# Attention block with token mixing, convolution and expert-weighted low-rank output

A Trainium2 kernel in raw Bass, and a series of changes to it. Each change is traced through the code, then its result is given.

The kernel processes 2048 tokens as `GROUPS` = 8 groups of `GT` = 256, and its pipelined loop overlaps the front half of group g (mixing, key/value, query, softmax) with the back half of group g-1 (attention output, convolution, expert coefficients, low-rank output). Operands are split into a `HI` and a `LO` part, written by different instructions, and `split_mm` forms each such product from three PE matmuls into PSUM. SP issues most loads, stores and key spreads, ACT makes most `HI` parts and exponentials, while DVE and Pool make `LO` parts and the softmax steps. The 20 weight chunks pass through five staging slots, two of which lie in `x1`. Counting semaphores alone order the engines, and most waits name the running count for their group or weight.

## The inputs

The reference program's inputs, by name, type and shape:

~~~text
x: float32 [64, 32, 512]
cond_128: float32 [64, 128]
fside_S_0: float32 [32]
L0_cond_W0: float32 [128, 128]
L0_cond_b0: float32 [128]
L0_cond_W1: float32 [128, 128]
L0_cond_b1: float32 [128]
L0_cond_W2: float32 [128, 8]
L0_cond_b2: float32 [8]
L0_cond_weight: float32 [8, 32, 32, 1]
L0_cond_bias_k: float32 [8, 32]
L0_attn_Wq: float32 [512, 512]
L0_attn_Wkv: float32 [512, 32]
L0_attn_Wo: float32 [512, 512]
L0_cond2_weight: float32 [32, 8, 9]
L0_cond2_c_weight: float32 [32, 128]
L0_ffn_W_org: float32 [512, 512]
L0_ffn_lora_down: float32 [8, 512, 64]
L0_ffn_lora_up: float32 [8, 64, 512]
L0_ffn_lora_keys: float32 [8, 128]
L0_ffn_Wq: float32 [128, 512]
~~~

## The kernel

This version passes the check below. Parts that the changes do not touch are left out, as marked.

~~~python
import concourse.bass as bass
from concourse import mybir
from contextlib import ExitStack
F32 = mybir.dt.float32
F32R = mybir.dt.float32r
ALU = mybir.AluOpType
ACT = mybir.ActivationFunctionType
AX = mybir.AxisListType
P = 128
BATCH, SEQ, DIM = 64, 32, 512
TOK = BATCH * SEQ
GROUPS = 8
GT = TOK // GROUPS
GB = GT // SEQ
NQ = GT // P
PH = DIM // P
HEADS, HD = 32, 16
HC = P // HD
PAIRS = GB // 2
EXPERTS, RANK = 8, 64
MIX = 8
HI, LO = 0, 1
START = dict(sel=128, qmask=16, condT=64, w0=128, w1=128, w2=8, b0=1, b1=1, b2=8, bank_bias=128, bank_w=256, kdiag=8,
             cwT=128, fside=1)
KEEP = dict(alibi=256, kvscale=1, quad=4, lane=4, even=1, odd=1, keysT=8, wq2=512, ones=128, ident=128)
def columns(pack):
    at, out = 0, {}
    for name, n in pack.items():
        out[name] = (at, at + n)
        at += n
    return out, at
START_AT, START_N = columns(START)
KEEP_AT, KEEP_N = columns(KEEP)
WEIGHTS = ["wq", "wo", "wd", "worg", "wu"]
def build(nc, x_d, start_d, keep_d, kvc_d, w_d, swap_d, out_d):
    ctx = ExitStack()
    with ctx:
        def sb(name, shape, dt=F32):
            return ctx.enter_context(nc.sbuf_tensor(name, shape, dt))
        def sem(name):
            return ctx.enter_context(nc.semaphore(name))
        W = {n: sb(n, [P, 2, PH, DIM], F32R) for n in WEIGHTS}
# ... lines 43 to 76 left out
        def st(name):
            a, b = START_AT[name]
            return start[:, a:b]
        def kp(name):
            a, b = KEEP_AT[name]
            return keep[:, a:b]
        def q_half(s, k):
            return q_x[:, s, :].rearrange("p (b c s) -> p b c s", b=GB, c=PH)[:, :, 2 * k:2 * k + 2, :]
        def av_part(half, q):
            return avbank[q][0:64].rearrange("p a (b h s) -> p (a b) h s", b=2, h=HC)[:, :, 4 * half:4 * half + 4]
        def o_part(s, half, q):
            return o_h[64 * half:64 * half + 64, s, :, q * P:(q + 1) * P].rearrange("p h (s b) -> p b h s", b=4)
        def yt_view(q):
            return ytbank[q].rearrange("p (b t o) -> p b t o", b=4, t=PH)
        def y_part(s, q):
            return c1_y[:, s, :, q * P:(q + 1) * P].rearrange("p t (o b) -> p b t o", b=4)
# ... lines 93 to 97 left out
        def pb(name, banks=1):
            return ctx.enter_context(nc.psum_tensor(name, [P, banks, DIM], F32))
# ... lines 100 to 141 left out
        NW = len(WEIGHTS) * PH
        SLOTS = 5
        def stage(n):
            u = n % SLOTS
            return staging[:, u, :] if u < 3 else x1[:, u - 3, :]
        NB4 = BATCH // 4
        CO = 9
        block = ctx.enter_context(nc.Block())
        @block.sync
        def _(sp):
            sp.dma_start(start[:, 0:START_N], start_d).then_inc(start_in, 16)
            def load_weight(n):
                if n >= SLOTS:
                    sp.wait_ge(w_hi, n - SLOTS + 1)
                    sp.wait_ge(w_lo, n - SLOTS + 1)
                name, c = WEIGHTS[n // PH], n % PH
                sp.dma_start(stage(n), w_d[name][:, c * DIM:(c + 1) * DIM]).then_inc(stage_in[n % SLOTS], 16)
            def spread_k(g, heads):
                sp.wait_ge(kv_hi, g + 1)
                sp.wait_ge(kv_lo, g + 1)
                for h in heads:
                    src = 32 * (h % 4)
                    sp.dma_start(kdiag[HD * h:HD * (h + 1), :, h, :].bitcast(F32),
                                 kv_hl[src:src + HD, :, :].bitcast(F32)).then_inc(k_spread, 16)
            def load_x(g):
                sp.dma_start(xin[:].rearrange("p (q c) -> p q c", q=NQ),
                             x_g[:, bass.ds(g, 1)].squeeze(1)).then_inc(x_in, 16)
            def load_x1(g, q):
                sp.dma_start(x1[:, q, :], x_g[:, bass.ds(g, 1), q].squeeze(1)).then_inc(x1_in[q], 16)
            def by_phase(b, g=None):
                for q in range(NQ):
                    sp.wait_ge(x1_add, NQ * b + q + 1)
                    sp.dma_start(swap_rows[q], x1[:, q, :].rearrange("p (t j) -> p t j", t=PH)).then_inc(swap_out[q], 16)
                for q in range(NQ):
                    sp.wait_ge(swap_out[q], 16 * (b + 1))
                    sp.dma_start(xin[:, q * DIM:(q + 1) * DIM], swap_cols[q]).then_inc(xph_in[q], 16)
                    if g is not None:
                        spread_k(g, range(1) if q == 0 else range(1, HC))
            def store(b, last):
                for q in range(NQ):
                    sp.wait_ge(out_add, NQ * b + q + 1)
                    sp.dma_start(out_g[:, bass.ds(b, 1), q].squeeze(1), x1[:, q, :]).then_inc(out_done[q], 16)
                for q in range(NQ):
                    sp.wait_ge(out_done[q], 16 * (b + 1))
                    if not last:
                        load_x1(b + 1, q)
            for n in range(17):
                load_weight(n)
            sp.wait_ge(x_hi, 1)
            sp.wait_ge(x_lo, NQ)
            load_x(1)
            sp.wait_ge(zeroed, 3)
            spread_k(0, range(HC))
            for n in range(17, NW):
                load_weight(n)
            sp.wait_ge(w_hi, NW)
            sp.wait_ge(w_lo, NW)
            for q in range(NQ):
                load_x1(0, q)
            with sp.Fori(1, GROUPS - 1) as g:
                by_phase(g - 1, g)
                sp.wait_ge(xph_hi, NQ * g)
                sp.wait_ge(xph_lo, NQ * g)
                load_x(g + 1)
                store(g - 1, False)
            by_phase(GROUPS - 2, GROUPS - 1)
            store(GROUPS - 2, False)
            by_phase(GROUPS - 1)
            store(GROUPS - 1, True)
        @block.tensor
        def _(pe):
            def split_mm(out, a_hi, a_lo, b_hi, b_lo, first, last):
                pe.matmul(out, a_hi, b_hi, start=first, stop=False)
                pe.matmul(out, a_hi, b_lo, start=False, stop=False)
                return pe.matmul(out, a_lo, b_hi, start=False, stop=last)
            pe.wait_ge(start_in, 16)
            pe.matmul(small[:, 0:BATCH], st("w0"), st("condT"), start=True, stop=True).then_inc(mlp_mm, 1)
            pe.matmul(sc[0][:, 0:BATCH], st("cwT"), st("condT"), start=True, stop=True).then_inc(ctx_mm, 1)
            pe.wait_ge(mlp_act, 1)
            pe.matmul(small[:, 0:BATCH], st("w1"), hmlp[:, 0, :], start=True, stop=True).then_inc(mlp_mm, 1)
            pe.wait_ge(mlp_act, 2)
            pe.matmul(small[0:BATCH, 0:MIX], hmlp[:, 1, :], st("w2"), start=True, stop=True).then_inc(mlp_mm, 1)
            pe.wait_ge(mixs_dve, 7)
            pe.matmul(small[:, 0:NB4 * MIX], st("sel")[0:BATCH, :], diag_att[0:BATCH, :],
                      start=True, stop=True).then_inc(mlp_mm, 1)
            def agg_part(c):
                pe.wait_ge(agg_outer, c + 1)
                if c == 0:
                    pe.wait_ge(keep_in, 16)
                    pe.wait_ge(ctx_done, 1)
                if c >= 2:
                    pe.wait_ge(agg_done, c - 1)
                pe.matmul(sc[c % 2], ones, aggb[:, c * DIM:(c + 1) * DIM], start=True, stop=True).then_inc(agg_mm, 1)
            def mix(g):
                pe.wait_ge(x_hi, g + 1)
                pe.wait_ge(x_lo, NQ * (g + 1))
                pe.wait_ge(mix_ready, g + 1)
                for k in range(2):
                    for t in range(2 * k, 2 * k + 2):
                        for q in range(NQ):
                            at = (t % 2) * GT + q * P
                            xs = [q_x[:, s, q * DIM + t * P:q * DIM + (t + 1) * P] for s in (HI, LO)]
                            ms = [mixd[:, s, q].rearrange("p a b -> p (a b)") for s in (HI, LO)]
                            mm = split_mm(feat[k][:, at:at + P], xs[HI], xs[LO], ms[HI], ms[LO], True, True)
                    mm.then_inc(c1_mm, 1)
            def kv_and_q(g):
                pe.wait_ge(kvc_hi, 1)
                pe.wait_ge(kvc_lo, 1)
                for t in range(PH):
                    if t % 2 == 0:
                        pe.wait_ge(c1_hi, 2 * g + t // 2 + 1)
                        pe.wait_ge(c1_lo, 2 * g + t // 2 + 1)
                    ws = [wkv[:, s, t].rearrange("p r n -> p (r n)") for s in (HI, LO)]
                    mm = split_mm(small[:, 0:GT], ws[HI], ws[LO], c1_y[:, HI, t, :], c1_y[:, LO, t, :],
                                  t == 0, t == PH - 1)
                mm.then_inc(kv_mm, 1)
                pe.wait_ge(w_hi, PH)
                pe.wait_ge(w_lo, PH)
                for c in range(PH):
                    for t in range(PH):
                        ws = [W["wq"][:, s, t, c * P:(c + 1) * P] for s in (HI, LO)]
                        at = (c % 2) * GT
                        mm = split_mm(feat[c // 2][:, at:at + GT], ws[HI], ws[LO],
                                      c1_y[:, HI, t, :], c1_y[:, LO, t, :], t == 0, t == PH - 1)
                    if c % 2:
                        mm.then_inc(q_mm, 1)
# ... lines 268 to 314 left out
            def transpose_y(b, q, with_front):
                pe.wait_ge(y_t, NQ * b + q + 1)
                if q == 0 and with_front:
                    pe.wait_ge(q_lo, 2 * (b + 1) + 2)
                for m in range(4):
                    mm = pe.transpose(ytbank[q][:, m * P:(m + 1) * P], tmp[:, q, m * P:(m + 1) * P], kp("ident"))
                mm.then_inc(yt_mm, 1)
            def coef_query(b):
                pe.wait_ge(y_sum, NQ * (b + 1))
                for t in range(PH):
                    mm = pe.matmul(small[:, 0:GB], kp("wq2")[:, t * P:(t + 1) * P], ysum[:, t, :],
                                   start=(t == 0), stop=(t == PH - 1))
                mm.then_inc(co_mm, 1)
            def coef_scores(b):
                pe.wait_ge(co_dve, CO * b + 2)
                pe.matmul(small[:, 64:64 + GB * EXPERTS], ones, co[:, 1, :], start=True, stop=True)\
                  .then_inc(co_mm, 1)
# ... lines 332 to 343 left out
            def base(b, q):
                if q == 0:
                    pe.wait_ge(w_hi, 4 * PH)
                    pe.wait_ge(w_lo, 4 * PH)
                pe.wait_ge(y_hi, NQ * b + q + 1)
                pe.wait_ge(y_lo, NQ * b + q + 1)
                for t in range(PH):
                    ys = [c1_y[:, s, t, q * P:(q + 1) * P] for s in (HI, LO)]
                    split_mm(row[q], ys[HI], ys[LO], W["worg"][:, HI, t, :], W["worg"][:, LO, t, :],
                             t == 0, False)
            def lora_up(b):
                pe.wait_ge(w_hi, 5 * PH)
                pe.wait_ge(w_lo, 5 * PH)
                for k in range(2):
                    pe.wait_ge(h_hi, 2 * b + k + 1)
                    pe.wait_ge(h_lo, 2 * b + k + 1)
                    for q in range(NQ):
                        for e in (2 * k, 2 * k + 1):
                            hs = [o_h[:, s, e, q * P:(q + 1) * P] for s in (HI, LO)]
                            mm = split_mm(row[q], hs[HI], hs[LO], W["wu"][:, HI, e, :], W["wu"][:, LO, e, :],
                                          False, e == PH - 1)
                        if k == 1:
                            mm.then_inc(out_mm, 1)
            mix(0)
            agg_part(0)
            kv_and_q(0)
            for c in range(1, 4):
                agg_part(c)
            pe.wait_ge(zeroed, 3)
            pe.wait_ge(agg_done, 4)
            for p in range(PAIRS):
                scores(0, p)
            with pe.Fori(1, GROUPS) as g:
                attend(g - 1, 0)
                mix(g)
                attend(g - 1, 1)
                out_proj(g - 1)
                kv_and_q(g)
                conv(g - 1, True)
                transpose_y(g - 1, 0, True)
                scores(g, 0)
                transpose_y(g - 1, 1, True)
                scores(g, 1)
# ... lines 387 to 410 left out
        def _(act):
            def copy(out, in_):
                return act.activation(out, in_, ACT.Copy)
            act.dma_start(xin[:].rearrange("p (q c) -> p q c", q=NQ), x_g[:, 0]).then_inc(x_in, 16)
            act.dma_start(tmp[:, 0, :], kvc_d).then_inc(kvc_in, 16)
            act.dma_start(keep[:], keep_d).then_inc(keep_in, 16)
            def split_weight(n):
                act.wait_ge(stage_in[n % SLOTS], 16 * (n // SLOTS + 1))
                copy(W[WEIGHTS[n // PH]][:, HI, n % PH, :], stage(n)).then_inc(w_hi, 1)
            def x_split(g):
                act.wait_ge(x_in, 16 * (g + 1))
                copy(q_x[:, HI, :], xin[:]).then_inc(x_hi, 1)
            def aggb_copy(c):
                act.wait_ge(agg_mm, c + 1)
                copy(aggb[:, c * DIM:(c + 1) * DIM], sc[c % 2]).then_inc(agg_done, 1)
            def c1_split(g):
                for k in range(2):
                    act.wait_ge(c1_t, 2 * g + k + 1)
                    copy(c1_y[:, HI, 2 * k:2 * k + 2, :].rearrange("p a b -> p (a b)"),
                         tmp[:, k, :]).then_inc(c1_hi, 1)
            def kv_split(g):
                act.wait_ge(kv_t, g + 1)
                copy(kv_hl[:, HI, :], kvt).then_inc(kv_hi, 1)
            def q_split(g, k):
                act.wait_ge(q_mm, 2 * g + k + 1)
                copy(q_half(HI, k), feat[k].rearrange("p (c b s) -> p b c s", c=2, b=GB)).then_inc(q_hi, 1)
            def exp(g, p):
                act.wait_ge(s_sub, PAIRS * g + p + 1)
                act.activation(soft[:, p % 3, :], soft[:, p % 3, :], ACT.Exp).then_inc(s_exp, 1)
            def probs_split(g, p):
                act.wait_ge(s_tr, PAIRS * g + p + 1)
                copy(probsT[:, HI, 2 * p:2 * p + 2].rearrange("p a b c -> p (a b c)"),
                     soft[:, 3 + p % 2, :]).then_inc(p_hi, 1)
            def o_split(b):
                for q in range(NQ):
                    act.wait_ge(av_mm, NQ * b + q + 1)
                    for half in range(2):
                        copy(o_part(HI, half, q), av_part(half, q)).then_inc(o_hi, 1)
            def xph_split(b, q):
                act.wait_ge(xph_in[q], 16 * (b + 1))
                copy(xphase[:, HI, 4 * q:4 * q + 4, 1:P + 1],
                     xin[:, q * DIM:(q + 1) * DIM].rearrange("p (b j) -> p b j", b=4)).then_inc(xph_hi, 1)
            def y_split(b, q):
                act.wait_ge(yt_mm, NQ * b + q + 1)
                copy(y_part(HI, q), yt_view(q)).then_inc(y_hi, 1)
            def coef_exp(b):
                act.wait_ge(co_dve, CO * b + 4)
                act.activation(co[:, 3, :], co[:, 2, :], ACT.Exp,
                               scale=1.0 / (SEQ * 128.0 ** 0.5)).then_inc(co_exp, 1)
            def h_split(b, k):
                act.wait_ge(h_t, 2 * b + k + 1)
                copy(o_h[:, HI, 2 * k:2 * k + 2, :].rearrange("p a b -> p (a b)"),
                     tmp[:, k, :]).then_inc(h_hi, 1)
            def front_and_back(g, last):
                b = g - 1
                o_split(b)
                c1_split(g)
                kv_split(g)
                q_split(g, 0)
                xph_split(b, 0)
                q_split(g, 1)
                xph_split(b, 1)
                y_split(b, 0)
                y_split(b, 1)
                exp(g, 0)
                exp(g, 1)
                exp(g, 2)
                probs_split(g, 0)
                coef_exp(b)
                probs_split(g, 1)
                exp(g, 3)
                h_split(b, 0)
                h_split(b, 1)
                if not last:
                    x_split(g + 1)
                probs_split(g, 2)
                probs_split(g, 3)
            act.wait_ge(mlp_mm, 1)
            act.activation(hmlp[:, 0, :], small[:, 0:BATCH], ACT.Gelu, bias=st("b0")).then_inc(mlp_act, 1)
            act.wait_ge(kvc_in, 16)
            copy(wkv[:, HI], kv_in.unsqueeze(2).to_broadcast((P, PH, 4, 2 * HD)))
            copy(wconv[:, HI].rearrange("p a b -> p (a b)"), tmp[:, 0, 128:512]).then_inc(kvc_hi, 1)
            act.wait_ge(mlp_mm, 2)
            act.activation(hmlp[:, 1, :], small[:, 0:BATCH], ACT.Gelu, bias=st("b1")).then_inc(mlp_act, 1)
            split_weight(0)
            split_weight(1)
            x_split(0)
            split_weight(2)
            act.wait_ge(mixs_dve, 3)
            act.activation(mixs[0:BATCH, 8:8 + MIX], mixs[0:BATCH, 0:MIX], ACT.Exp).then_inc(mixs_exp, 1)
            for n in range(3, 9):
                split_weight(n)
            aggb_copy(0)
            c1_split(0)
            for n in range(9, 12):
                split_weight(n)
            kv_split(0)
            q_split(0, 0)
            q_split(0, 1)
            for c in range(1, 4):
                aggb_copy(c)
            for n in range(12, 17):
                split_weight(n)
            exp(0, 0)
            exp(0, 1)
            act.wait_ge(s_mm, PAIRS)
            x_split(1)
            exp(0, 2)
            probs_split(0, 0)
            exp(0, 3)
            probs_split(0, 1)
            probs_split(0, 2)
            probs_split(0, 3)
            for n in range(17, NW):
                split_weight(n)
            with act.Fori(1, GROUPS - 1) as g:
                front_and_back(g, False)
# ... lines 528 to 538 left out
        def _(pool):
            def lo_of(out, whole, hi):
                return pool.tensor_tensor(out, whole, hi.bitcast(F32), ALU.subtract)
            pool.memset(kdiag[:].bitcast(F32).rearrange("p a b c -> p (a b c)"), 0.0).then_inc(zeroed, 1)
            pool.memset(vdiag[:].bitcast(F32).rearrange("p s b z c d -> p (s b z c d)"), 0.0).then_inc(zeroed, 1)
            pool.memset(xphase[:, :, :, 0:P + 2:P + 1].bitcast(F32), 0.0).then_inc(zeroed, 1)
            def split_weight(n):
                pool.wait_ge(w_hi, n + 1)
                pool.wait_ge(w_lo, n)
                w = W[WEIGHTS[n // PH]]
                lo_of(w[:, LO, n % PH, :], stage(n), w[:, HI, n % PH, :]).then_inc(w_lo, 1)
            def x_split(g):
                pool.wait_ge(x_hi, g + 1)
                for q in range(NQ):
                    sl = slice(q * DIM, (q + 1) * DIM)
                    lo_of(q_x[:, LO, sl], xin[:, sl], q_x[:, HI, sl]).then_inc(x_lo, 1)
            def mix_product(g):
                for q in range(NQ):
                    last = pool.tensor_tensor(
                        soft[:, 1, q * 256:(q + 1) * 256].rearrange("p (o k) -> p o k", k=MIX),
                        mix_att[:, bass.ds(NQ * g + q, 1), :].to_broadcast((P, SEQ, MIX)),
                        keep_bank[:].rearrange("p (o k) -> p o k", k=MIX), ALU.mult)
                return last
            def mix_diag(g):
                pool.wait_ge(mix_split, 2 * (g + 1))
                pool.tensor_tensor(
                    mixd[:].rearrange("p s q m o -> p (s q) m o"),
                    mix_hl[:].bitcast(F32).rearrange("p s q o -> p (s q) o").unsqueeze(2)
                    .to_broadcast((P, 2 * NQ, 4, SEQ)),
                    kp("lane").unsqueeze(1).unsqueeze(3).to_broadcast((P, 2 * NQ, 4, SEQ)),
                    ALU.mult).then_inc(mix_ready, 1)
            def c1_split(g):
                for k in range(2):
                    pool.wait_ge(c1_hi, 2 * g + k + 1)
                    sl = [c1_y[:, s, 2 * k:2 * k + 2, :].rearrange("p a b -> p (a b)") for s in (HI, LO)]
                    lo_of(sl[LO], tmp[:, k, :], sl[HI]).then_inc(c1_lo, 1)
            def v_spread(g):
                pool.wait_ge(zeroed, 3)
                pool.wait_ge(v_tr, g + 1)
                pool.tensor_tensor(
                    vdiag[:, :, :, 0].rearrange("p s b c d -> p (s b) c d"),
                    vnat.rearrange("p (n e) -> p n e", e=2 * HD)[:, :, HD:2 * HD].unsqueeze(2)
                    .to_broadcast((P, 2 * GB, 4, HD)),
                    kp("quad").unsqueeze(1).unsqueeze(3).to_broadcast((P, 2 * GB, 4, HD)),
                    ALU.mult).then_inc(v_ready, 1)
            def heads(ap):
                return ap.rearrange("p (h k) -> p h k", k=SEQ)
            def s_subtract(g, p):
                pool.wait_ge(s_max, PAIRS * g + p + 1)
                s = heads(soft[:, p % 3, :])
                pool.tensor_tensor(s, s, smx[:, p, :].unsqueeze(2).to_broadcast((P, 2 * HC, SEQ)),
                                   ALU.subtract).then_inc(s_sub, 1)
            def s_normalize(g, p):
                pool.wait_ge(s_rec, PAIRS * g + p + 1)
                s = heads(soft[:, p % 3, :])
                pool.tensor_tensor(s, s, srec[:, p, :].unsqueeze(2).to_broadcast((P, 2 * HC, SEQ)),
                                   ALU.mult).then_inc(s_norm, 1)
# ... lines 596 to 631 left out
            def body(g, last):
                c1_split(g)
                v_spread(g)
                s_subtract(g, 0)
                s_subtract(g, 1)
                s_normalize(g, 0)
                s_subtract(g, 2)
                s_normalize(g, 1)
                s_subtract(g, 3)
                s_normalize(g, 2)
                if not last:
                    pool.wait_ge(s_tr, PAIRS * g + 2)
                    mix_product(g + 1).then_inc(mix_prod, 1)
                s_normalize(g, 3)
                if not last:
                    x_split(g + 1)
                    mix_diag(g + 1)
# ... lines 649 to 652 left out
        def _(dve):
            add, sub, mult = ALU.add, ALU.subtract, ALU.mult
            def heads(ap):
                return ap.rearrange("p (h k) -> p h k", k=SEQ)
            def split_weight(n):
                dve.wait_ge(w_hi, n + 1)
                w = W[WEIGHTS[n // PH]]
                dve.tensor_tensor(w[:, LO, n % PH, :], stage(n), w[:, HI, n % PH, :].bitcast(F32), sub)\
                   .then_inc(w_lo, 1)
            dve.wait_ge(start_in, 16)
            dve.tensor_copy(keep_bank[:], st("bank_w")).then_inc(bank_kept, 1)
            dve.wait_ge(ctx_mm, 1)
            dve.tensor_scalar(ctxb[:], sc[0][:, 0:BATCH], st("fside"), None, add).then_inc(ctx_done, 1)
            split_weight(0)
            split_weight(1)
            lg, B = mixs[0:BATCH], BATCH
            dve.wait_ge(mlp_mm, 3)
            dve.tensor_tensor(lg[:, 0:MIX], small[0:B, 0:MIX], st("b2")[0:B, :], add).then_inc(mixs_dve, 1)
            dve.wait_ge(mixs_dve, 1)
            dve.tensor_reduce(lg[:, 16:17], lg[:, 0:MIX], AX.X, ALU.max).then_inc(mixs_dve, 1)
            dve.wait_ge(mixs_dve, 2)
            dve.tensor_scalar(lg[:, 0:MIX], lg[:, 0:MIX], lg[:, 16:17], None, sub).then_inc(mixs_dve, 1)
            dve.wait_ge(mixs_exp, 1)
            dve.tensor_reduce(lg[:, 17:18], lg[:, 8:8 + MIX], AX.X, add).then_inc(mixs_dve, 1)
            dve.wait_ge(mixs_dve, 4)
            dve.reciprocal(lg[:, 18:19], lg[:, 17:18]).then_inc(mixs_dve, 1)
            dve.wait_ge(mixs_dve, 5)
            dve.tensor_scalar(lg[:, 0:MIX], lg[:, 8:8 + MIX], lg[:, 18:19], None, mult).then_inc(mixs_dve, 1)
            dve.wait_ge(mixs_dve, 6)
            dve.tensor_tensor(diag_att[0:B, :].rearrange("p (q k) -> p q k", k=MIX),
                              lg[:, 0:MIX].unsqueeze(1).to_broadcast((B, NB4, MIX)),
                              st("qmask")[0:B, :].unsqueeze(2).to_broadcast((B, NB4, MIX)), mult)\
               .then_inc(mixs_dve, 1)
            dve.wait_ge(mlp_mm, 4)
            dve.tensor_copy(mix_att[:], small[:, 0:NB4 * MIX].rearrange("p (q k) -> p q k", k=MIX))\
               .then_inc(mixs_dve, 1)
            dve.wait_ge(mixs_dve, 8)
            def mix_reduce(g, first):
                dve.wait_ge(mix_prod, g + 1)
                dve.tensor_reduce(mix_a[:].rearrange("p q o -> p (q o)"),
                                  soft[:, 1, :].rearrange("p (n k) -> p n k", k=MIX), AX.X, add)\
                   .then_inc(mix_red, 1)
                dve.wait_ge(mix_red, g + 1)
                if not first:
                    dve.wait_ge(c1_mm, 2 * g)
                dve.tensor_copy(mix_hl[:, HI], mix_a[:]).then_inc(mix_split, 1)
                dve.wait_ge(mix_split, 2 * g + 1)
                dve.tensor_tensor(mix_hl[:, LO], mix_a[:], mix_hl[:, HI].bitcast(F32), sub).then_inc(mix_split, 1)
            dve.wait_ge(bank_kept, 1)
            for q in range(NQ):
                last = dve.tensor_tensor(
                    soft[:, 1, q * 256:(q + 1) * 256].rearrange("p (o k) -> p o k", k=MIX),
                    mix_att[:, q:q + 1, :].to_broadcast((P, SEQ, MIX)),
                    keep_bank[:].rearrange("p (o k) -> p o k", k=MIX), mult)
            last.then_inc(mix_prod, 1)
            dve.tensor_tensor(diag_att.rearrange("p (q k) -> p q k", k=MIX), mix_att[:],
                              st("kdiag").unsqueeze(1).to_broadcast((P, NB4, MIX)), mult).then_inc(mixs_dve, 1)
            mix_reduce(0, True)
            dve.wait_ge(mixs_dve, 9)
            dve.tensor_reduce(attd[:], diag_att.rearrange("p (q k) -> p q k", k=MIX), AX.X, add)\
               .then_inc(mixs_dve, 1)
            split_weight(2)
            split_weight(3)
            def c1_bias(g, first):
                for k in range(2):
                    if first:
                        dve.wait_ge(agg_done, 1)
                    dve.wait_ge(c1_mm, 2 * g + k + 1)
                    dve.tensor_tensor(tmp[:, k, :].rearrange("p (t n) -> p t n", t=2),
                                      feat[k].rearrange("p (t n) -> p t n", t=2),
                                      aggb[:, bass.ds(g * GT, GT)].unsqueeze(1).to_broadcast((P, 2, GT)), add)\
                       .then_inc(c1_t, 1)
            def kv(g):
                dve.wait_ge(kv_mm, g + 1)
                dve.tensor_scalar(kvt, small[:, 0:GT], kp("kvscale"), None, mult).then_inc(kv_t, 1)
                dve.wait_ge(kv_hi, g + 1)
                dve.tensor_tensor(kv_hl[:, LO, :], kvt, kv_hl[:, HI, :].bitcast(F32), sub).then_inc(kv_lo, 1)
                dve.wait_ge(kv_lo, g + 1)
                dve.transpose(vnat, kv_hl.bitcast(F32).rearrange("p s n -> p (s n)")).then_inc(v_tr, 1)
            def q_rest(g, k):
                dve.wait_ge(q_hi, 2 * g + k + 1)
                dve.tensor_tensor(q_half(LO, k), feat[k].rearrange("p (c b s) -> p b c s", c=2, b=GB),
                                  q_half(HI, k).bitcast(F32), sub).then_inc(q_lo, 1)
            def xph_rest(b, q):
                dve.wait_ge(xph_hi, NQ * b + q + 1)
                dve.tensor_tensor(xphase[:, LO, 4 * q:4 * q + 4, 1:P + 1],
                                  xin[:, q * DIM:(q + 1) * DIM].rearrange("p (b j) -> p b j", b=4),
                                  xphase[:, HI, 4 * q:4 * q + 4, 1:P + 1].bitcast(F32), sub).then_inc(xph_lo, 1)
            def h_rest(b, k):
                dve.wait_ge(h_hi, 2 * b + k + 1)
                sl = [o_h[:, s, 2 * k:2 * k + 2, :].rearrange("p a b -> p (a b)") for s in (HI, LO)]
                dve.tensor_tensor(sl[LO], tmp[:, k, :], sl[HI].bitcast(F32), sub).then_inc(h_lo, 1)
            def s_biased(g, p, first):
                n = PAIRS * g + p
                dve.wait_ge(s_mm, n + 1)
                if p == 3:
                    dve.wait_ge(s_tr, n - 2)
                elif not first:
                    dve.wait_ge(s_tr, PAIRS * g)
                s = soft[:, p % 3, :]
                dve.tensor_tensor(s.rearrange("p (b n) -> p b n", b=2), sc[p % 2].rearrange("p (b n) -> p b n", b=2),
                                  kp("alibi").unsqueeze(1).to_broadcast((P, 2, GT)), add).then_inc(s_bias, 1)
                dve.wait_ge(s_bias, n + 1)
                dve.tensor_reduce(smx[:, p, :], heads(s), AX.X, ALU.max).then_inc(s_max, 1)
            def s_total(g, p):
                n = PAIRS * g + p
                dve.wait_ge(s_exp, n + 1)
                dve.tensor_reduce(ssum[:, p, :], heads(soft[:, p % 3, :]), AX.X, add).then_inc(s_sum, 1)
                dve.wait_ge(s_sum, n + 1)
                dve.reciprocal(srec[:, p, :], ssum[:, p, :]).then_inc(s_rec, 1)
            def s_transpose(g, p, first):
                n = PAIRS * g + p
                dve.wait_ge(s_norm, n + 1)
                if not first or p >= 2:
                    dve.wait_ge(p_lo, n - 1)
                dve.transpose(soft[:, 3 + p % 2, :], soft[:, p % 3, :]).then_inc(s_tr, 1)
            def probs_rest(g, p):
                dve.wait_ge(p_hi, PAIRS * g + p + 1)
                sl = [probsT[:, s, 2 * p:2 * p + 2].rearrange("p a b c -> p (a b c)") for s in (HI, LO)]
                dve.tensor_tensor(sl[LO], soft[:, 3 + p % 2, :], sl[HI].bitcast(F32), sub).then_inc(p_lo, 1)
            def o_rest(b, q):
                dve.wait_ge(o_hi, 2 * (NQ * b + q + 1))
                for half in range(2):
                    dve.tensor_tensor(o_part(LO, half, q), av_part(half, q),
                                      o_part(HI, half, q).bitcast(F32), sub).then_inc(o_lo, 1)
            def attn_residual(b):
                for q in range(NQ):
                    dve.wait_ge(x1_in[q], 16 * (b + 1))
                    dve.wait_ge(wo_mm, NQ * b + q + 1)
                    dve.tensor_tensor(x1[:, q, :], row[q], x1[:, q, :], add).then_inc(x1_add, 1)
            def y_context(b, with_front):
                for q in range(NQ):
                    dve.wait_ge(y_mm, NQ * b + q + 1)
                    if with_front:
                        dve.wait_ge(c1_lo, 2 * (b + 2))
                        dve.wait_ge(v_ready, b + 2)
                    dve.tensor_tensor(
                        tmp[:, q, :].rearrange("p (b j) -> p b j", b=4), ybank[q].rearrange("p (b j) -> p b j", b=4),
                        ctxb[:, bass.ds(b * GB + 4 * q, 4)].unsqueeze(2).to_broadcast((P, 4, P)), add)\
                       .then_inc(y_t, 1)
            def y_rest(b, q):
                dve.wait_ge(yt_mm, NQ * b + q + 1)
                dve.wait_ge(y_hi, NQ * b + q + 1)
                dve.tensor_tensor(y_part(LO, q), yt_view(q), y_part(HI, q).bitcast(F32), sub).then_inc(y_lo, 1)
            def y_total(b):
                for q in range(NQ):
                    dve.tensor_reduce(ysum[:, :, 4 * q:4 * q + 4],
                                      ytbank[q].rearrange("p (b t o) -> p t b o", b=4, t=PH), AX.X, add)\
                       .then_inc(y_sum, 1)
            def coef_1(b):
                dve.wait_ge(co_mm, 2 * b + 1)
                dve.tensor_copy(co[:, 0, 0:GB], small[:, 0:GB]).then_inc(co_dve, 1)
                dve.wait_ge(co_dve, CO * b + 1)
                dve.tensor_tensor(co[:, 1, :].rearrange("p (b e) -> p b e", e=EXPERTS),
                                  co[:, 0, 0:GB].unsqueeze(2).to_broadcast((P, GB, EXPERTS)),
                                  kp("keysT").unsqueeze(1).to_broadcast((P, GB, EXPERTS)), mult)\
                   .then_inc(co_dve, 1)
            def coef_2(b):
                lg = small[:, 64:64 + GB * EXPERTS].rearrange("p (b e) -> p b e", e=EXPERTS)
                ex = co[:, 3, :].rearrange("p (b e) -> p b e", e=EXPERTS)
                dve.wait_ge(co_mm, 2 * b + 2)
                dve.tensor_reduce(comx[:, 0, :], lg, AX.X, ALU.max).then_inc(co_dve, 1)
                dve.wait_ge(co_dve, CO * b + 3)
                dve.tensor_tensor(co[:, 2, :].rearrange("p (b e) -> p b e", e=EXPERTS), lg,
                                  comx[:, 0, :].unsqueeze(2).to_broadcast((P, GB, EXPERTS)), sub)\
                   .then_inc(co_dve, 1)
                return ex
            def coef_3(b):
                ex = co[:, 3, :].rearrange("p (b e) -> p b e", e=EXPERTS)
                dve.wait_ge(co_exp, b + 1)
                dve.tensor_reduce(comx[:, 1, :], ex, AX.X, add).then_inc(co_dve, 1)
                dve.wait_ge(co_dve, CO * b + 5)
                dve.reciprocal(comx[:, 2, :], comx[:, 1, :]).then_inc(co_dve, 1)
                dve.wait_ge(co_dve, CO * b + 6)
                dve.tensor_tensor(ex, ex, comx[:, 2, :].unsqueeze(2).to_broadcast((P, GB, EXPERTS)), mult)\
                   .then_inc(co_dve, 1)
                dve.wait_ge(co_dve, CO * b + 7)
                pairs = co[:, 3, :].rearrange("p (b c e) -> p c b e", c=EXPERTS // 2, e=2)
                dve.tensor_scalar(coef[:, 0], pairs[:, :, :, 0], kp("even"), None, mult).then_inc(co_dve, 1)
                dve.wait_ge(co_dve, CO * b + 8)
                dve.scalar_tensor_tensor(out=coef[:, 1], in0=pairs[:, :, :, 1], scalar=kp("odd"),
                                         in1=coef[:, 0], op0=mult, op1=add).then_inc(co_dve, 1)
            def hidden(b, k):
                dve.wait_ge(h_mm, 2 * b + k + 1)
                dve.wait_ge(co_dve, CO * (b + 1))
                dve.wait_ge(yt_mm, NQ * b + k + 1)
                dve.tensor_tensor(
                    tmp[:, k, :].rearrange("p (e s b) -> p e s b", s=SEQ, b=4),
                    feat[k].rearrange("p (e s b) -> p e s b", s=SEQ, b=4),
                    coef[:, 1, 2 * k:2 * k + 2, :].rearrange("p e (q b) -> p (e q) b", b=4).unsqueeze(2)
                    .to_broadcast((P, 2 * NQ, SEQ, 4)), mult)\
                   .then_inc(h_t, 1)
            def out_residual(b):
                for q in range(NQ):
                    dve.wait_ge(out_mm, NQ * b + q + 1)
                    dve.wait_ge(xph_in[q], 16 * (b + 1))
                    dve.tensor_tensor(x1[:, q, :], row[q], x1[:, q, :], add).then_inc(out_add, 1)
            c1_bias(0, True)
            dve.wait_ge(keep_in, 16)
            kv(0)
            q_rest(0, 0)
            q_rest(0, 1)
            s_biased(0, 0, True)
            s_biased(0, 1, True)
            s_total(0, 0)
            s_biased(0, 2, True)
            s_total(0, 1)
            s_transpose(0, 0, True)
            s_biased(0, 3, True)
            s_total(0, 2)
            s_transpose(0, 1, True)
            probs_rest(0, 0)
            s_total(0, 3)
            s_transpose(0, 2, True)
            probs_rest(0, 1)
            s_transpose(0, 3, True)
            probs_rest(0, 2)
            probs_rest(0, 3)
            mix_reduce(1, False)
            def body(g, last):
                b = g - 1
                o_rest(b, 0)
                c1_bias(g, False)
                o_rest(b, 1)
                attn_residual(b)
                kv(g)
                for k in range(2):
                    q_rest(g, k)
                    xph_rest(b, k)
                y_context(b, True)
                y_rest(b, 0)
                s_biased(g, 0, False)
                y_rest(b, 1)
                s_biased(g, 1, False)
                y_total(b)
                s_total(g, 0)
                s_biased(g, 2, False)
                coef_1(b)
                s_total(g, 1)
                s_transpose(g, 0, False)
                s_biased(g, 3, False)
                coef_2(b)
                s_transpose(g, 1, False)
                coef_3(b)
                s_total(g, 2)
                probs_rest(g, 0)
                hidden(b, 0)
                probs_rest(g, 1)
                h_rest(b, 0)
                s_transpose(g, 2, False)
                hidden(b, 1)
                s_total(g, 3)
                h_rest(b, 1)
                if not last:
                    mix_reduce(g + 1, False)
                s_transpose(g, 3, False)
                probs_rest(g, 2)
                probs_rest(g, 3)
                out_residual(b)
            with dve.Fori(1, GROUPS - 1) as g:
                body(g, False)
            body(GROUPS - 1, True)
            b = GROUPS - 1
            o_rest(b, 0)
            o_rest(b, 1)
            attn_residual(b)
            xph_rest(b, 0)
            xph_rest(b, 1)
            y_context(b, False)
            y_rest(b, 0)
            y_rest(b, 1)
            y_total(b)
            coef_1(b)
# ... lines 926 to 931 left out
def kernel(**inputs):
# ... lines 933 to 937 left out
    J = DIM // PH
    def by_phase(rows):
        return rows.reshape(J, PH, -1)
    def cols_by_phase(m):
        return m.reshape(m.shape[0], J, PH).transpose(0, 2, 1).reshape(m.shape[0], DIM)
    def spread_rows(m, n=P):
        return np.broadcast_to(m.reshape(1, -1), (n, m.size))
# ... lines 945 to 982 left out
    start = dict(
# ... lines 984 to 988 left out
        cwT=np.tile(a["L0_cond2_c_weight"].T, (1, PH)), fside=np.tile(a["fside_S_0"], PH).reshape(P, 1))
# ... lines 990 to 1005 left out
    d = {k: nc.dram_tensor(k, v.shape, F32, kind="ExternalInput").ap() for k, v in arrays.items()}
    out = nc.dram_tensor("out", (TOK, DIM), F32, kind="ExternalOutput").ap()
    swap = nc.dram_tensor("swap", (NQ, PH, SEQ, 4, J), F32, kind="Internal").ap()
# ... lines 1009 to 1014 left out
~~~

## The check

Each version is built for the chip and then run in the instruction-level simulator with its race detector on. The run must end, and the outputs must be finite and agree with the reference within bounds. A version can fail by a data race (a PSUM bank conflict among them), a semaphore race, a deadlock, NaN or inf, wrong values, a read of memory that it has not written, or a refusal by the build. The simulator fills memory that was never written with NaN and refuses most reads of bytes that still belong to an earlier tile.

## Change 1, to the kernel above

~~~diff
--- before.py
+++ after.py
@@ -492,7 +492,6 @@
             copy(wconv[:, HI].rearrange("p a b -> p (a b)"), tmp[:, 0, 128:512]).then_inc(kvc_hi, 1)
             act.wait_ge(mlp_mm, 2)
             act.activation(hmlp[:, 1, :], small[:, 0:BATCH], ACT.Gelu, bias=st("b1")).then_inc(mlp_act, 1)
-            split_weight(0)
             split_weight(1)
             x_split(0)
             split_weight(2)
~~~

The change removes the call `split_weight(0)` from ACT's prologue, so that ACT's weight splits begin with `split_weight(1)`. Two things are to be checked: whether the `HI` part of chunk 0 of `W["wq"]` is written before DVE's `split_weight(0)` and the matmuls read it, and whether `w_hi` reaches `n + 1` exactly when weight `n` is split, up to `NW`.

ACT's `split_weight(0)` was the call that copied `stage(0)` into `W["wq"][:, HI, 0, :]`. ACT's later calls start at `split_weight(1)`, which writes chunk 1 and raises `w_hi` from 0 to 1. DVE still calls `split_weight(0)` near the top of its prologue, where `dve.wait_ge(w_hi, n + 1)` asks for `w_hi` at 1. The copy of chunk 1 satisfies that wait. DVE then subtracts `w[:, HI, n % PH, :]` with n = 0, and those bytes of `wq` were never written, so the instruction reads uninitialized memory. The matmuls come later: `kv_and_q` waits for `w_hi` and `w_lo` at 4 before touching `W["wq"]`.

`w_hi` now stands at n after weight n is split, one below the n + 1 that each wait assumes. Nineteen splits end at 19, while SP's `sp.wait_ge(w_hi, NW)` asks for 20. That wait could never be met, but it lies at the end of the weight loads, far behind DVE's first low-half subtract. The read of unwritten `wq` is met first.

Verdict: it reads memory that it has not written, or goes out of bounds.

Result: the version read memory that it had not written, or went out of bounds.

~~~text
RuntimeError: Attempt to read data for sbuf tensor wq (id: 6) accessed memory that's uninitialized
~~~

## Change 2, to the kernel above

~~~diff
--- before.py
+++ after.py
@@ -190,9 +190,7 @@
             sp.wait_ge(x_hi, 1)
             sp.wait_ge(x_lo, NQ)
             load_x(1)
-            sp.wait_ge(zeroed, 3)
-            spread_k(0, range(HC))
-            for n in range(17, NW):
+            for n in range(13, NW):
                 load_weight(n)
             sp.wait_ge(w_hi, NW)
             sp.wait_ge(w_lo, NW)
@@ -364,8 +362,8 @@
                                           False, e == PH - 1)
                         if k == 1:
                             mm.then_inc(out_mm, 1)
+            agg_part(0)
             mix(0)
-            agg_part(0)
             kv_and_q(0)
             for c in range(1, 4):
                 agg_part(c)
~~~

On SP the change drops the `zeroed` wait and `spread_k(0, range(HC))` after `load_x(1)` and starts the second weight loop at 13; on PE it puts `agg_part(0)` before `mix(0)`. Two things are to be checked: whether `kdiag` is filled and `k_spread` raised for group 0 before `scores(0, p)`, and whether each weight is loaded once, so that `stage_in` counts match `split_weight`.

SP's remaining spreads are the `spread_k(g, ...)` calls inside `by_phase`, with g from 1 to 7. Group 0's call is gone, so before `scores(0, p)` `kdiag` holds only the zeros of Pool's memset and `k_spread` is 0. That loses group 0's keys, but nothing there stops SP's queue, which goes on with its loads.

The first loop loads weights 0 to 16 and the second 13 to 19, so 13 to 16 are loaded twice. Weight 13 has `n % SLOTS` = 3, and `stage(13)` is `x1[:, 0, :]`. Its load waits for `w_hi` and `w_lo` at 9. The second time both counts are already past that, because load 16 waited for 12. Between the two loads SP waits only on `w_hi`, `w_lo`, `x_hi` and `x_lo`, never on `stage_in[3]` at 48.

The Trainium skill's DMA page says that sharing a queue does not order two DMAs' writes. The second write of `x1` therefore races the first. `stage_in[3]` also reaches 64, the count `split_weight(18)` awaits, without load 18.

Verdict: it fails with a data race.

Result: the version failed with a data race.

~~~text
RaceCondition: Single-core race (core 0)
WRITE(x1) without proper synchronization with prior op WRITE(x1) that updates stage_in3 to 48, but this WRITE only waited on stage_in3 >= 32. Both are SDMA packets (numbered per (queue, engine) ring, over the whole run, in the order their producers registered them): prior is packets on HWDGE queue of SP (qSPDynamicHW) engines 0,1,2,3,4,5,6,7,8,9,10,11,12,13,14,15 (#14 on engine 0); current is packets on HWDGE queue of SP (qSPDynamicHW) engines 0,1,2,3,4,5,6,7,8,9,10,11,12,13,14,15 (#19 on engine 0): same ring (engine 0), but no packet from #14 up to (not including) #19 carries DMB or WB, and a [cut]
[cut]
~~~

## Change 3, to the kernel above

~~~diff
--- before.py
+++ after.py
@@ -699,20 +699,20 @@
                 dve.wait_ge(mix_split, 2 * g + 1)
                 dve.tensor_tensor(mix_hl[:, LO], mix_a[:], mix_hl[:, HI].bitcast(F32), sub).then_inc(mix_split, 1)
             dve.wait_ge(bank_kept, 1)
+            dve.tensor_tensor(diag_att.rearrange("p (q k) -> p q k", k=MIX), mix_att[:],
+                              st("kdiag").unsqueeze(1).to_broadcast((P, NB4, MIX)), mult).then_inc(mixs_dve, 1)
+            dve.wait_ge(mixs_dve, 9)
+            dve.tensor_reduce(attd[:], diag_att.rearrange("p (q k) -> p q k", k=MIX), AX.X, add)\
+               .then_inc(mixs_dve, 1)
             for q in range(NQ):
                 last = dve.tensor_tensor(
                     soft[:, 1, q * 256:(q + 1) * 256].rearrange("p (o k) -> p o k", k=MIX),
                     mix_att[:, q:q + 1, :].to_broadcast((P, SEQ, MIX)),
                     keep_bank[:].rearrange("p (o k) -> p o k", k=MIX), mult)
             last.then_inc(mix_prod, 1)
-            dve.tensor_tensor(diag_att.rearrange("p (q k) -> p q k", k=MIX), mix_att[:],
-                              st("kdiag").unsqueeze(1).to_broadcast((P, NB4, MIX)), mult).then_inc(mixs_dve, 1)
-            mix_reduce(0, True)
-            dve.wait_ge(mixs_dve, 9)
-            dve.tensor_reduce(attd[:], diag_att.rearrange("p (q k) -> p q k", k=MIX), AX.X, add)\
-               .then_inc(mixs_dve, 1)
-            split_weight(2)
-            split_weight(3)
+            mix_reduce(0, soft[:, 1, :])
+            for n in range(2, 7):
+                split_weight(n)
             def c1_bias(g, first):
                 for k in range(2):
                     if first:
~~~

On DVE the change computes `diag_att` and `attd` before the first mix product, calls `mix_reduce(0, ...)` with `soft[:, 1, :]` as `first`, and extends the weight splits from 2 and 3 to 2 through 6. Two things are to be checked: whether `w_lo` rises once per weight across DVE and Pool, and whether `w_hi` can reach 7 before DVE runs `c1_bias(0, True)`.

SP ends its weight phase with `sp.wait_ge(w_lo, NW)`, that is 20. In the version it starts from, DVE splits weights 0 to 3 and supplies 4 of those counts; Pool's `split_weight(n)`, which waits for `w_lo` at n, supplies the 16 for weights 4 to 19. DVE now also splits 4, 5 and 6. DVE's `split_weight(4)` waits only for `w_hi` at 5. Pool's waits for `w_hi` at 5 and `w_lo` at 4, and DVE's split of weight 3 raises `w_lo` to 4. Pool's wait covers DVE through weight 3, not weight 4. Both engines write `w[:, LO, 0, :]` of `wo` with no order between them: a data race. The count is damaged too, as three extra increments let `w_lo` reach 16 with only thirteen weights done.

The second place holds. Before `aggb_copy(0)`, ACT splits weights 0 to 8. Loads 5 and 6 need `w_hi` and `w_lo` at 1 and 2, given by splits 0 and 1, and `mixs_dve` at 3 comes earlier on DVE. So `w_hi` reaches 7 without `c1_bias(0, True)`, and DVE runs into the doubled write.

Verdict: it fails with a data race.

Result: the version failed with a data race.

~~~text
RaceCondition: Single-core race (core 0)
WRITE(wo) without proper synchronization with prior op WRITE(wo) which is DVE instruction #22, but this WRITE is only synchronized with DVE instructions through #21.
Prior Instruction I-1479 : DVE TensorTensor wait:S[w_hi]>=5 out=[dt.float32r@wo_set+2048:[[4096, 128], [1, 512]]] in=[dt.float32@x1_set+512:[[1024, 128], [1, 512]], dt.float32@wo_set:[[4096, 128], [1, 512]]] op=AluOpType.subtract  update:S[w_lo]++1
Current Instruction I-1259 :  PL TensorTensor wait:S[w_lo]>=4 out=[dt.float32r@wo_set+2048:[[4096, 128], [1, 512]]] in=[dt.float32@x1_set+512:[[1024, 128], [1, 512]], dt.float32@wo_set:[[4096, 128], [1, 512]]] op=AluOpType.subtract  update:S[w_lo]++1
~~~
